# A change to a kernel

A Trainium2 kernel in raw Bass. Each change is traced through the code before it is run; then its result is given, and at the end why.

## The inputs

The reference program's inputs, by name, type and shape:

~~~text
x: float32 [8, 128, 256]
ctx_2048: float32 [8, 128, 256]
mask_BxS2_bk0: bool [8, 128]
mask_BxS2_ik0: int32 [8, 128]
g_xattn: float32 [2]
g_ffn: float32 [2]
L0_ffn_w1: float32 [1024, 256]
L0_ffn_w2: float32 [1024, 256]
L0_ffn_w3: float32 [256, 1024]
L1_xattn_Wq: float32 [256, 256]
L1_xattn_bq: float32 [256]
L1_xattn_Wk: float32 [256, 256]
L1_xattn_bk: float32 [256]
L1_xattn_Wv: float32 [256, 256]
L1_xattn_bv: float32 [256]
L1_xattn_Wo: float32 [256, 256]
L1_xattn_bo: float32 [256]
L1_xattn_ln_gamma: float32 [256]
L1_xattn_ln_beta: float32 [256]
L1_xattn_residual_scale: float32 []
L1_ffn_w_gate: float32 [1024, 256]
L1_ffn_w_up: float32 [1024, 256]
L1_ffn_w_down: float32 [256, 1024]
~~~

## The kernel

This version passes the check below. Parts that the changes do not touch are left out, as marked.

~~~python
import math
from contextlib import ExitStack
import concourse.bass as bass
from concourse import mybir
P = 128
NT = 8
D = 256
DC = D // P
FF = 1024
FC = FF // P
HALF = FF // 2
GS = 64
# ... lines 13 to 23 left out
NEG = 1e30
MAGIC = 1.5 * 2.0 ** 23
CLIP = 50.0
# ... lines 27 to 32 stand in the diff
I32 = mybir.dt.int32
ALU = mybir.AluOpType
ACT = mybir.ActivationFunctionType
AX = mybir.AxisListType
def live(u):
    return 0 <= u < NT
def need(eng, sem, value):
    if value > 0:
        eng.wait_ge(sem, value)
# ... lines 42 to 44 left out
def gated_block(nc, x, ctx, ctx_t, mask_b, mask_i, scalars, w0_in, w3_0, wqkvo, bq, bk, bv, bo,
                gamma, beta, w1_in, wd_1, ident_in, heads_in, out):
    with ExitStack() as stack:
        def sb(name, shape, dt=F32):
            return stack.enter_context(nc.sbuf_tensor(name, shape, dt))
        def sem(name):
            return stack.enter_context(nc.semaphore(name))
        X = sb("X", [P, NT, D])
# ... lines 53 to 61 stand in the diff
        TANHG = sb("TANHG", [P, 4])
        VG = sb("VG", [P, NT])
        ident = sb("ident", [P, P])
        HM = sb("HM", [P, HPC])
        ONES = sb("ONES", [P, P])
        WARM = sb("WARM", [P, 1])
# ... lines 68 to 74 stand in the diff
        WLO = sb("WLO", [P, 3, DC * FF], F32R)
        WQK = sb("WQK", [P, 4, DC, D])
        BQ = sb("BQ", [P, DC])
        BK = sb("BK", [P, DC])
# ... lines 79 to 95 left out
        SM = sb("SM", [P, 2, P])
        NMX = sb("NMX", [P, 2])
        EX = sb("EX", [P, 2, P])
        SUM = sb("SUM", [P, 2])
        RC = sb("RC", [P, 1])
        RR = sb("RR", [P, 1])
        ET = sb("ET", [P, 2, P])
# ... lines 103 to 105 left out
        XQ = sb("XQ", [P, 2, D])
        XQH = sb("XQH", [P, 2, DC, P], F32R)
        XQL = sb("XQL", [P, 2, DC, P], F32R)
# ... lines 109 to 114 stand in the diff
        HQH = sb("HQH", [P, FC, P], F32R)
        HQL = sb("HQL", [P, FC, P], F32R)
# ... lines 117 to 124 stand in the diff
        QM = sb("QM", [P, 2, DC, 2, P])
        PR = HBQ[:].rearrange("p (b a) n -> p b (a n)", b=2)
        RD = sb("RD", [P, P // 2])
        OT = sb("OT", [P, D])
# ... lines 129 to 133 left out
        HTH = SGN[:, 0, :].rearrange("p (c n) -> p c n", c=DC)
# ... lines 135 to 139 left out
        PB = [stack.enter_context(nc.psum_tensor(f"PB{i}", [P, 512], F32)) for i in range(8)]
        def sgn(m, c, a, b):
            return SGN[:, m, c * FF + a:c * FF + b]
        def sgn3(j):
            return SGN[:, 2, j * D:(j + 1) * D]
        def wcol(W, m, c, j):
            return W[:, m, c * FF + j * P:c * FF + (j + 1) * P]
# ... lines 147 to 150 left out
        def flat(W):
            return W[:].rearrange("p m n -> p (m n)")
        def head_at(h):
# ... lines 154 to 160 stand in the diff
        set_c = sem("set_c")
        set_q = sem("set_q")
        st_in, mv_in = sem("st_in"), sem("mv_in")
        st_done, mv_ready = sem("st_done"), sem("mv_ready")
        ve_ready, rstd_ready = sem("ve_ready"), sem("rstd_ready")
# ... lines 166 to 183 stand in the diff
            sem("d_" + n) for n in ("ln", "t", "hh", "hl", "gu", "sil", "g", "gh", "gl", "dn",
                                    "sum"))
        stored = sem("stored")
        block = stack.enter_context(nc.Block())
        @block.sync
        def _(sp):
            for part, ts in (("x", slice(0, NT // 2)), ("x2", slice(NT // 2, NT))):
                sp.dma_start(X[:, ts, :], x.rearrange("t p d -> p t d")[:, ts, :]
# ... lines 192 to 212 stand in the diff
            for i in range(NT // 2):
                sp.wait_ge(x_done, 2 * i + 3 * NT + 2)
                sp.dma_start(o[i], X[:, 2 * i:2 * i + 2, :]).then_inc(stored, 16)
            sp.wait_ge(stored, 16 * NT // 2)
        @block.gpsimd
        def _(pool):
            nc.gpsimd.memset(MHALF[:], -0.5).then_inc(set_pool, 1)
            nc.gpsimd.memset(ONES[:], 1.0).then_inc(set_pool, 1)
            nc.gpsimd.memset(V1[:], 0.0).then_inc(set_pool, 1)
            nc.gpsimd.memset(SEL[:], 0.0).then_inc(set_pool, 1)
            pool.wait_ge(set_pool, 4)
            for r in range(2 * CT4):
                nc.gpsimd.memset(SEL[:, r, r:r + 1], 1.0).then_inc(set_pool, 1)
            nc.gpsimd.memset(SEL[:, 0, 2 * CT4:], 1.0).then_inc(set_pool, 1)
# ... lines 227 to 230 left out
            pool.wait_ge(set_pool, 1)
# ... lines 232 to 237 left out
            pool.wait_ge(ld["ident"], 16)
# ... lines 239 to 281 left out
            def v_tile(t, p):
                for e in range(2):
                    need(pool, c_pv, t - 1)
                    nc.gpsimd.tensor_tensor(
# ... lines 286 to 290 left out
                        ALU.add).then_inc(c_v, 1)
            def step_c(t, p):
# ... lines 293 to 303 left out
                if live(t - 2):
                    pool.wait_ge(c_d1, t - 1)
                    nc.gpsimd.tensor_tensor(D2[:], D1[:], GAM[:], ALU.mult).then_inc(c_d2, 1)
                    pool.wait_ge(c_d2, t - 1)
                    pool.wait_ge(c_xb, t - 1)
                    nc.gpsimd.tensor_tensor(X[:, t - 2, :], X[:, t - 2, :], D2[:], ALU.add
                                            ).then_inc(x_done, 1)
                if live(t):
                    pool.wait_ge(ln_done, t + 1 + 2 * NT)
                    nc.gpsimd.tensor_tensor(X[:, t, :], X[:, t, :], BET[:], ALU.add
                                            ).then_inc(c_xb, 1)
            quantised_h(NT - 1, 1, 1)
# ... lines 316 to 322 stand in the diff
            pipeline(step_c, lag=3)
        @block.vector
        def _(dve):
            def stats_sum(t, p, m):
                dve.wait_ge(x_done, m + 1)
                nc.vector.bn_stats(ST[:, p, :], X[:, t, :]).then_inc(st_done, 1)
# ... lines 329 to 339 left out
            def norm(t, p, stage):
                n = t + stage * NT
                need(dve, xt_done, n - 1)
                if stage == 0:
                    dve.wait_ge(rstd_ready, 1 if t < NT // 2 else 2)
                else:
                    dve.wait_ge(rstd_ready, n - NT + 3)
                nc.vector.tensor_scalar(XH[:, p, :], X[:, t, :], MVS[:, bass.ds(t, 1), 0],
                                        RSTD[:, bass.ds(t, 1)], ALU.subtract, ALU.mult
                                        ).then_inc(ln_done, 1)
            for half in range(2):
                ts = range(half * NT // 2, (half + 1) * NT // 2)
                dve.wait_ge(ld[("x", "x2")[half]], 16)
                for t in ts:
                    nc.vector.bn_stats(STA[:, t, :], X[:, t, :]).then_inc(st_in, 1)
                for t in ts:
                    dve.wait_ge(st_in, t + 1)
                    nc.vector.bn_aggr(MVS[:, t, :], STA[:, t, :]).then_inc(mv_in, 1)
                dve.wait_ge(mv_in, ts[-1] + 1)
# ... lines 359 to 396 stand in the diff
                    norm(t + 2, p, 0)
                if live(t - 1):
                    dve.wait_ge(a_rc, 2 * t)
                    dve.wait_ge(a_ro, t)
                    nc.vector.scalar_tensor_tensor(
                        out=X[:, t - 1, :], in0=PB[7 - p][:, 0:D], scalar=RR[:],
                        in1=X[:, t - 1, :], op0=ALU.mult, op1=ALU.add).then_inc(x_done, 1)
                if live(t - 2):
                    stats_mean(t - 2, p, t - 2)
                if live(t - 1):
# ... lines 407 to 419 stand in the diff
                return buf.rearrange("p (g s) -> p g s", s=GS)
            def x_absmax(t, p):
                dve.wait_ge(ln_done, t + NT + 1)
                nc.vector.tensor_reduce(XSD[:, p, :], x_view(XH[:, p, :]), AX.X, ALU.max,
                                        apply_absolute_value=True).then_inc(b_xd, 1)
            def x_step(t, p):
                dve.wait_ge(b_xd, 5 * t + 1)
                nc.vector.tensor_scalar(XSD[:, p, :], XSD[:, p, :], Q_EPS, 1.0 / QB, ALU.max,
                                        ALU.mult).then_inc(b_xd, 1)
# ... lines 429 to 440 left out
            def x_quantised(t, p):
                dve.wait_ge(b_xd, 5 * t + 5)
                nc.vector.tensor_tensor(x_view(XQ[:, p, :]), x_view(XV[:]),
                                        XSD[:, p, :].unsqueeze(2).broadcast_to(x_groups),
                                        ALU.mult).then_inc(b_xq, 1)
# ... lines 446 to 467 left out
            def h_product(t, p, half):
# ... lines 469 to 471 left out
                nc.vector.scalar_tensor_tensor(
                    out=h_part(p, half), in0=PB[2 * half + 1][:], scalar=WSC[:, 1:2],
                    in1=SIL[:, half, :], op0=ALU.mult, op1=ALU.mult).then_inc(b_h, 1)
# ... lines 475 to 480 left out
            def h_step(t, p, half):
                dve.wait_ge(b_am, 2 * t + half + 1)
                nc.vector.tensor_scalar(HSD[:, p, h_groups(half)], HSD[:, p, h_groups(half)],
                                        Q_EPS, 1.0 / QB, ALU.max, ALU.mult).then_inc(b_sd, 1)
# ... lines 485 to 488 left out
            def update_b(u, p):
                dve.wait_ge(b_y, 2 * u + 2)
                nc.vector.scalar_tensor_tensor(
                    out=X[:, u, :], in0=PB[7][:, 0:D], scalar=WSC[:, 2:3], in1=X[:, u, :],
                    op0=ALU.mult, op1=ALU.add).then_inc(x_done, 1)
            def lo_h(u, k):
                dve.wait_ge(b_hh, 2 * u + k + 1)
                js = slice(4 * k, 4 * k + 4)
# ... lines 497 to 502 stand in the diff
                if quant:
                    norm(u, pu, 1)
# ... lines 505 to 533 left out
                    lo_x(u, pu)
                if live(t - 2):
# ... lines 536 to 547 stand in the diff
            nc.vector.tensor_tensor(BQM[:], BQ[:].unsqueeze(2).broadcast_to([P, DC, 2]),
                                    PAR[:].unsqueeze(1).broadcast_to([P, DC, 2]), ALU.mult
                                    ).then_inc(set_q, 1)
            nc.vector.tensor_scalar(SC_HI[:], MASKI[:], 0.5, None, ALU.is_gt).then_inc(set_dve, 1)
            nc.vector.tensor_scalar(RES[:], GATES[:, 4:5], 0.0, RES_MAX, ALU.max, ALU.min
                                    ).then_inc(set_dve, 1)
            dve.wait_ge(set_dve, n0 + 2)
            nc.vector.tensor_scalar(SC_HI[:], SC_HI[:], EXP_HI, EXP_LO, ALU.mult, ALU.max
                                    ).then_inc(set_dve, 1)
            nc.vector.tensor_scalar(BO[:], BO[:], RES[:], None, ALU.mult).then_inc(set_dve, 1)
            nc.vector.tensor_scalar(GAM[:], GAM[:], TANHG[:, 1:2], None, ALU.mult
                                    ).then_inc(set_dve, 1)
            nc.vector.tensor_scalar(BET[:], BET[:], TANHG[:, 1:2], None, ALU.mult
# ... lines 561 to 573 stand in the diff
            lo_h(NT - 1, 0)
            update_b(NT - 2, 0)
# ... lines 576 to 651 left out
            def update_d(g):
                for k in range(TPG):
# ... lines 654 to 656 left out
                    if k == 2:
                        dve.wait_ge(d_dn, FC * (g + 1))
                    nc.vector.scalar_tensor_tensor(
                        out=X[:, t, :], in0=down_bank(g, k), scalar=TANHG[:, 3:4],
                        in1=X[:, t, :], op0=ALU.mult, op1=ALU.add).then_inc(x_done, 1)
            for n in range(2, NG * FC):
# ... lines 663 to 670 left out
                if n >= FC and n % FC == 1:
                    update_d(n // FC - 1)
# ... lines 673 to 681 stand in the diff
                nc.scalar.activation(WARM[:], TANHG[:, 0:1], func).then_inc(set_act, 1)
                warm.count += 1
                act.wait_ge(set_act, warm.count)
            warm.count = 1
            def copy_ht(t, p, bank, ready, used, done, base=0):
                act.wait_ge(ready, t + base + 1)
# ... lines 688 to 704 stand in the diff
                    need(act, a_te, t - 1)
                    need(act, a_rc, 2 * t - 2)
                    nc.scalar.activation(EX[:, p, :], SM[:, p, :], ACT.Exp,
                                         bias=NMX[:, p:p + 1], accum_out=SUM[:, p:p + 1]
# ... lines 709 to 741 stand in the diff
                    act.wait_ge(ld["wd"], 16)
                s = bass.ds(t * D, D)
                nc.scalar.copy(WHI[:, :, s], WRAW[:, :, s]).then_inc(w_hi, 1)
            def q_out(t):
                act.wait_ge(set_q, 2)
                act.wait_ge(c_q, t + 1)
                need(act, c_s, 4 * (t - 1))
                for c in range(DC):
                    for e in range(2):
                        nc.scalar.activation(QM[:, t % 2, c, e, :],
                                             PB[4][:, D + c * P:D + (c + 1) * P], ACT.Identity,
                                             bias=BQM[:, c, e:e + 1], scale=PAR[:, e:e + 1]
                                             ).then_inc(c_qm, 1)
            def silu(t, half):
                act.wait_ge(b_gu, 2 * t + half + 1)
                need(act, b_h, 2 * t + half - 1)
                nc.scalar.activation(SIL[:, half, :], PB[2 * half][:], ACT.Silu,
                                     scale=WSC[:, 0:1]).then_inc(b_sil, 1)
            def round_h(t, p, half):
                h = HB[:, p, half * HALF:(half + 1) * HALF]
                act.wait_ge(b_v, 2 * t + half + 1)
                nc.scalar.activation(h, h, ACT.Copy, bias=MAGIC).then_inc(b_w, 1)
                act.wait_ge(b_w, 4 * t + 2 * half + 1)
                nc.scalar.activation(h, h, ACT.Copy, bias=-MAGIC).then_inc(b_w, 1)
            def hi_h(u, k):
                act.wait_ge(b_ht, 2 * u + k + 1)
                need(act, b_y, 2 * u + k - 1)
                nc.scalar.copy(HQH[:, 4 * k:4 * k + 4, :].rearrange("p c n -> p (c n)"),
                               PB[5 + k][:]).then_inc(b_hh, 1)
            def step_b(t, p):
                if live(t):
                    silu(t, 0)
                if live(t - 1):
                    round_h(t - 1, 1 - p, 1)
# ... lines 776 to 783 stand in the diff
                    round_h(t, p, 0)
# ... lines 785 to 798 stand in the diff
            hi_h(NT - 1, 0)
            q_out(0)
            hi_h(NT - 1, 1)
            def hi_d(u):
                act.wait_ge(d_t, u + 1)
                nc.scalar.copy(HTH[:, :, bass.ds(u * P, P)],
                               PB[6][:, D:2 * D].rearrange("p (c n) -> p c n", c=DC)
                               ).then_inc(d_hh, 1)
            def exp_c(t, p, b):
                act.wait_ge(c_s, 4 * t + b + 1)
                need(act, c_pv, t - 1)
                nc.scalar.activation(PR[:, p, b * 512:(b + 1) * 512], PB[b][:], ACT.Exp,
                                     scale=1.0 / math.sqrt(HD)).then_inc(c_ex, 1)
            def values_out(u):
                act.wait_ge(c_pv, u + 1)
                need(act, c_o, u)
                nc.scalar.copy(PV[:], PB[6][:, 0:D]).then_inc(c_pc, 1)
# ... lines 816 to 846 left out
            def hi_gu(n):
                act.wait_ge(d_g, n + 1)
                nc.scalar.copy(GUH[:, n % 2, :], GU[:, n % 2, :]).then_inc(d_gh, 1)
            warm(ACT.Silu)
            for n in range(NG * FC):
# ... lines 852 to 859 left out
                    hi_d(NT - 3)
                if n == 1:
# ... lines 862 to 867 stand in the diff
                for c in range(DC):
                    mm = nc.tensor.transpose(PB[bank][:, c * P:(c + 1) * P],
                                             src[:, c * P:(c + 1) * P], ident[:])
                mm.then_inc(done, 1)
            def xt_a(t, p):
                pe.wait_ge(ln_done, t + 1)
                need(pe, a_ht, t - 1)
# ... lines 875 to 881 stand in the diff
                                          start=(c == 0), stop=(c == DC - 1))
                mm.then_inc(a_sc, 1)
            def step_a(t, p):
                if live(t + 1):
# ... lines 886 to 893 stand in the diff
                if live(t):
                    pe.wait_ge(a_et, t + 1)
# ... lines 896 to 901 stand in the diff
            scores_a(0, 0)
            pe.wait_ge(ld["ctx"], 16)
            pipeline(step_a, lag=0)
            def transpose_xq(t, p):
                pe.wait_ge(b_xq, t + 1)
                need(pe, b_xl, t)
                transpose_x(XQ[:, p, :], 4, xt_done)
            def gate_up(t, p, half):
                need(pe, b_h, 2 * t + half - 1)
                a, b = half * HALF, (half + 1) * HALF
                for m in range(2):
                    for c in range(DC):
                        for k, part in enumerate((XQH, XQL)):
                            mm = nc.tensor.matmul(
                                PB[2 * half + m][:], part[:, p, c, :], sgn(m, c, a, b),
# ... lines 917 to 922 stand in the diff
                for j in range(4 * k, 4 * k + 4):
                    for i, part in enumerate((HQH, HQL)):
                        mm = nc.tensor.matmul(PB[7][:, 0:D], part[:, j, :], sgn3(j),
                                              start=(j == 0 and i == 0),
                                              stop=(j == FC - 1 and i == 1))
                mm.then_inc(b_y, 1)
            def transpose_hq(u, p, k):
                if u == 0:
# ... lines 931 to 961 stand in the diff
                    transpose_hq(t - 1, 1 - p, 0)
                if live(t - 2):
# ... lines 964 to 967 left out
                    gate_up(t, p, 1)
                if live(t + 1) and not (t == 0):
# ... lines 970 to 984 stand in the diff
                need(pe, c_qm, 4 * t)
                transpose_x(XH[:, p, :], 4, xt_done)
            def q(t, p):
                pe.wait_ge(c_ht, t + 1)
                for hc in range(DC):
                    for c in range(DC):
                        mm = nc.tensor.matmul(PB[4][:, D + hc * P:D + (hc + 1) * P],
                                              WQK[:, 0, c, hc * P:(hc + 1) * P], HT[:, p, c, :],
                                              start=(c == 0), stop=(c == DC - 1))
                mm.then_inc(c_q, 1)
            def head_sums(u, p):
                pe.wait_ge(c_p, u + 1)
                for c in range(DC):
                    for e in range(2):
                        for half in range(2):
                            r = (2 * c + e) * 2 + half
                            for j in range(CT4):
                                at = head_at(HPC * c + 2 * j + e) + half * (P // 2)
                                mm = nc.tensor.matmul(
# ... lines 1004 to 1006 left out
                mm.then_inc(c_dn, 1)
            def head_values(u, p):
                pe.wait_ge(c_v, 2 * u + 2)
                need(pe, c_pc, u)
                need(pe, d_hl, u - 2)
                for c in range(DC):
                    for e in range(2):
                        for j in range(CT4):
                            h = HPC * c + 2 * j + e
                            mm = nc.tensor.matmul(
# ... lines 1017 to 1019 left out
                mm.then_inc(c_pv, 1)
            def spread_sums(u):
                pe.wait_ge(c_rd, u + 1)
                for k in range(2 * DC):
                    at = D + k * (P // 2)
                    mm = nc.tensor.matmul(PB[7][:, at:at + P // 2], SPREAD[:, k, :], RD[:],
                                          start=True, stop=True)
                mm.then_inc(c_sp, 1)
            def delta(u):
                pe.wait_ge(c_o, u + 1)
                need(pe, c_de, u)
                for c in range(DC):
                    mm = nc.tensor.matmul(PB[5][:, 0:D], OT[:, c * P:(c + 1) * P],
                                          WQK[:, 3, c, :], start=(c == 0), stop=(c == DC - 1))
                mm.then_inc(c_dl, 1)
            def xd_t(u):
                pe.wait_ge(d_ln, u + 1)
                pe.wait_ge(c_pc, min(u + 3, NT))
                need(pe, d_hl, u)
                for c in range(DC):
                    mm = nc.tensor.transpose(PB[6][:, D + c * P:D + (c + 1) * P],
# ... lines 1041 to 1047 stand in the diff
                        rows = slice(HB32 * j, HB32 * (j + 1))
                        if c == 0:
                            need(pe, c_ex, 4 * t - 3 + j)
                        mm = nc.tensor.matmul(PB[j][:, 2 * c * P:2 * (c + 1) * P],
                                              KTA[rows, t, c, :], QM[rows, p, c, :, :],
                                              start=True, stop=True)
                        if c == DC - 1:
                            mm.then_inc(c_s, 1)
            def step_c(t, p):
                if live(t + 1):
                    q(t + 1, 1 - p)
                if t == 1:
                    pe.wait_ge(b_hl, 2 * NT)
                    pe.wait_ge(x_done, 2 * NT)
                    pe.wait_ge(set_spread, 2 * DC)
                if t == NT:
                    pe.wait_ge(c_ex, 4 * NT)
# ... lines 1065 to 1091 left out
            def gate_up_d(n):
# ... lines 1093 to 1098 left out
                for m in range(2):
                    terms = ((HTH, WHI), (HTL, WHI), (HTH, WLO))
                    for c in range(DC):
                        for i, (act_part, w_part) in enumerate(terms):
                            mm = nc.tensor.matmul(
# ... lines 1104 to 1107 left out
            def down_d(n):
# ... lines 1109 to 1113 left out
                for k in range(TPG):
                    ts = slice(k * P, (k + 1) * P)
                    terms = ((GUH, WHI), (GUH, WLO), (GUL, WHI))
                    for i, (act_part, w_part) in enumerate(terms):
                        mm = nc.tensor.matmul(
# ... lines 1119 to 1174 left out
~~~

## The check

Each version is built for the chip and then run in the instruction-level simulator with its race detector on. The run must end, and the outputs must be finite and agree with the reference within bounds. A version can fail by a data race, a semaphore race, a deadlock, NaN or inf, wrong values, a read of memory that it has not written, or a refusal by the build. The simulator fills memory that was never written with NaN and refuses most reads of bytes that still belong to an earlier tile. The race detector takes semaphore waits and drains, with what follows from them, as order. Queue order serves between TensorE's matmuls and transposes, except in the row-tile case below; on another engine it does not order a compute instruction's write after an earlier compute instruction's read, whatever the distance. It also counts as data races, when nothing orders them, two engines on one PSUM bank and 32-partition quadrant, reads included; two matmuls from different row tiles of one tiling mode into one bank and quadrant; and two Pool instructions in which different Q7 cores both read or both write the same 16 partitions, the cores being counted from each operand's start partition. A wait on an engine's compute instruction covers its earlier compute instructions. Most reads of SBUF or PSUM bytes last written under another tensor's name are refused, padding included.

## Change 1, to the kernel above

~~~diff
--- before.py
+++ after.py
@@ -27,6 +27,9 @@
 EXP_HI = math.exp(CLIP)
 EXP_LO = math.exp(-CLIP)
 RES_MAX = 0.3
+WARMUPS = 14
+KV_PARTS = (("k", 0), ("k", 1), ("v", 0), ("k", 2), ("v", 1), ("k", 3), ("v", 2), ("v", 3))
+KV_AT = (1, 2, 3, 4, 5, 6, 7, 8)
 F32 = mybir.dt.float32
 F32R = mybir.dt.float32r
 U8 = mybir.dt.uint8
@@ -53,9 +56,7 @@
         CTX = sb("CTX", [P, NT, D])
         CTXT = sb("CTXT", [P, DC, NT * P])
         MASK8 = sb("MASK8", [P, NT, P], U8)
-        MASKS = sb("MASKS", [P, 2, NT, P])
-        MASKF = MASKS[:, 0, :, :]
-        MASKB = MASKS[:, 1, :, :]
+        KTA = sb("KTA", [P, NT, DC, P])
         MASKI = sb("MASKI", [P, NT], I32)
         SC_HI = sb("SC_HI", [P, NT])
         GATES = sb("GATES", [P, 5])
@@ -68,7 +69,7 @@
         MHALF = sb("MHALF", [P, 1])
         WRAW = sb("WRAW", [P, 3, DC * FF])
         SGN = sb("SGN", [P, 3, DC * FF], F32R)
-        ABSP = sb("ABSP", [P, 3 * NT])
+        ABSP = sb("ABSP", [P, NT + 6])
         ABSS = sb("ABSS", [P, 3])
         WSC = sb("WSC", [P, 3])
         WHI = sb("WHI", [P, 3, DC * FF], F32R)
@@ -109,6 +110,7 @@
         SIL = sb("SIL", [P, 2, HALF])
         HBQ = sb("HBQ", [P, 4, FF])
         HB = HBQ[:, 0:2, :]
+        MASKB = HBQ[:, 3, :].rearrange("p (t n) -> p t n", t=NT)
         HSD = sb("HSD", [P, 2, FF // GS])
         HR = sb("HR", [P, 2, FF // GS])
         HQ = HBQ[:, 2:4, :]
@@ -117,8 +119,6 @@
         V1 = sb("V1", [P, 2, NH, HB32])
         SEL = sb("SEL", [P, 2 * CT4, HB32])
         SPREAD = sb("SPREAD", [P, 2 * DC, P])
-        KTA = MASKS[:].rearrange("p a t n -> p (a t n)").rearrange("p (t c n) -> p t c n", t=NT,
-                                                                    c=DC)
         VA = CTX
         PAR = sb("PAR", [P, 2])
         BQM = sb("BQM", [P, DC, 2])
@@ -154,7 +154,7 @@
             c, j, e = h // HPC, h % HPC // 2, h % 2
             return j * 4 * P + (2 * c + e) * P
         ld = {n: sem("ld_" + n) for n in ("x", "x2", "ctxt", "ctx", "mask", "small", "ident", "w0",
-                                          "w3", "qk", "bias", "w1", "wd")}
+                                          "w3", "qk", "kv", "bias", "w1", "wd")}
         set_act, set_dve, set_pool = sem("set_act"), sem("set_dve"), sem("set_pool")
         set_a = sem("set_a")
         set_spread = sem("set_spread")
@@ -166,18 +166,18 @@
         x_done = sem("x_done")
         ln_done = sem("ln_done")
         xt_done = sem("xt_done")
-        a_ht, a_sc, a_mk, a_mb, a_mx = (sem("a_" + n) for n in ("ht", "sc", "mk", "mb", "mx"))
+        a_ht, a_sc, a_mk, a_mx = (sem("a_" + n) for n in ("ht", "sc", "mk", "mx"))
         a_ex, a_te, a_et, a_ro, a_rc = (sem("a_" + n) for n in ("ex", "te", "et", "ro", "rc"))
         w_sgn, w_abs, w_abs1 = sem("w_sgn"), sem("w_abs"), sem("w_abs1")
         w_hi, w_lo = sem("w_hi"), sem("w_lo")
-        wsum, wsc = sem("wsum"), sem("wsc")
+        wsum, wsc, wsum3, wsc3 = sem("wsum"), sem("wsc"), sem("wsum3"), sem("wsc3")
         (b_xd, b_xq, b_xh, b_xl, b_gu, b_sil, b_h, b_am, b_sd, b_r, b_v, b_w, b_hq, b_ht, b_hh,
          b_hl, b_y) = (sem("b_" + n) for n in ("xd", "xq", "xh", "xl", "gu", "sil", "h", "am",
                                                "sd", "r", "v", "w", "hq", "ht", "hh", "hl", "y"))
-        (c_kv, c_kt, c_va, c_v, c_ht, c_q, c_qm, c_s, c_ex, c_p, c_dn,
+        (c_kv, c_kvo, c_v, c_ht, c_q, c_qm, c_s, c_ex, c_p, c_dn,
          c_pv, c_pc, c_rd, c_sp, c_o, c_dl, c_de, c_st, c_mv, c_nm, c_ve, c_r2, c_of, c_d1, c_d2,
          c_xb) = (
-            sem("c_" + n) for n in ("kv", "kt", "va", "v", "ht", "q", "qm",
+            sem("c_" + n) for n in ("kv", "kvo", "v", "ht", "q", "qm",
                                     "s", "ex", "p", "dn", "pv", "pc", "rd", "sp", "o", "dl", "de",
                                     "st", "mv", "nm", "ve", "r2", "of", "d1", "d2", "xb"))
         (d_ln, d_t, d_hh, d_hl, d_gu, d_sil, d_g, d_gh, d_gl, d_dn, d_sum) = (
@@ -192,21 +192,29 @@
                              ).then_inc(ld[part], 16)
             sp.dma_start(CTXT[:], ctx_t.rearrange("c p n -> p c n")).then_inc(ld["ctxt"], 16)
             sp.dma_start(CTX[:], ctx.rearrange("t p d -> p t d")).then_inc(ld["ctx"], 16)
-            sp.dma_start(WRAW[:, 0:2, :].rearrange("p m (c n) -> p m c n", c=DC),
-                         w0_in.rearrange("m c p n -> p m c n")).then_inc(ld["w0"], 16)
-            sp.dma_start(WRAW[:, 2, :].rearrange("p (j n) -> p j n", j=FC),
-                         w3_0.rearrange("j p n -> p j n")).then_inc(ld["w3"], 16)
+            sp.dma_start(WQK[:, 1:3, :, :], wqkvo.rearrange("m c p n -> p m c n")[:, 1:3, :, :]
+                         ).then_inc(ld["kv"], 16)
             sp.dma_start(MASKI[:], mask_i).then_inc(ld["bias"], 16)
             for dst, src in ((BV[:], bv), (BO[:], bo), (GAM[:], gamma), (BET[:], beta)):
                 sp.dma_start(dst, src.partition_broadcast(P)).then_inc(ld["bias"], 16)
             for dst, src in ((BQ[:], bq), (BK[:], bk), (HM[:], heads_in)):
                 sp.dma_start(dst, src).then_inc(ld["bias"], 16)
-            sp.dma_start(WQK[:], wqkvo.rearrange("m c p n -> p m c n")).then_inc(ld["qk"], 16)
+            for m in range(2):
+                sp.dma_start(WRAW[:, m, :].rearrange("p (c n) -> p c n", c=DC),
+                             w0_in.rearrange("m c p n -> p m c n")[:, m, :, :]
+                             ).then_inc(ld["w0"], 16)
+            sp.dma_start(WRAW[:, 2, :].rearrange("p (j n) -> p j n", j=FC),
+                         w3_0.rearrange("j p n -> p j n")).then_inc(ld["w3"], 16)
+            for m in (0, 3):
+                sp.dma_start(WQK[:, m, :, :], wqkvo.rearrange("m c p n -> p m c n")[:, m, :, :]
+                             ).then_inc(ld["qk"], 16)
             sp.wait_ge(w_sgn, NT)
-            sp.wait_ge(w_abs, NT)
+            sp.wait_ge(w_abs, 4)
             sp.wait_ge(w_abs1, NT)
             sp.dma_start(WRAW[:, 0:2, :].rearrange("p m (c n) -> p m c n", c=DC),
                          w1_in.rearrange("m c p n -> p m c n")).then_inc(ld["w1"], 16)
+            sp.wait_ge(w_sgn, NT + 2)
+            sp.wait_ge(w_abs, 6)
             sp.dma_start(WRAW[:, 2, :].rearrange("p (j n) -> p j n", j=FC),
                          wd_1.rearrange("j p n -> p j n")).then_inc(ld["wd"], 16)
             o = out.rearrange("(i b) p d -> i p b d", b=2)
@@ -316,7 +324,7 @@
             w_lo_slice(NT - 1)
             pool.wait_ge(set_c, 1)
             pool.wait_ge(set_pool, 3)
-            pool.wait_ge(c_va, NT)
+            pool.wait_ge(c_kvo, len(KV_PARTS))
             v_tile(0, 0)
             rstd(NT - 2, 2 * NT - 2)
             rstd(NT - 1, 2 * NT - 1)
@@ -359,38 +367,37 @@
                 th = slice(ts[0], ts[-1] + 1)
                 nc.vector.tensor_scalar(MVS[:, th, 1], MVS[:, th, 1], LN_EPS, None, ALU.add
                                         ).then_inc(ve_ready, 1)
-            norm(0, 0, 0)
-            norm(1, 1, 0)
-            dve.wait_ge(ld["mask"], 16)
-            nc.vector.tensor_copy(MASKF, MASK8[:]).then_inc(set_dve, 1)
-            dve.wait_ge(set_dve, 1)
-            nc.vector.tensor_scalar(MASKB, MASKF, -1.0, NEG, ALU.add, ALU.mult
-                                    ).then_inc(set_dve, 1)
-            nc.vector.tensor_reduce(VG[:], MASKF, AX.X, ALU.max).then_inc(set_dve, 1)
-            dve.wait_ge(set_dve, 3)
-            dve.wait_ge(set_act, 1)
-            nc.vector.tensor_scalar(VG[:], VG[:], TANHG[:, 0:1], None, ALU.mult
-                                    ).then_inc(set_a, 1)
+                if half == 0:
+                    norm(0, 0, 0)
+                    norm(1, 1, 0)
+                    dve.wait_ge(ld["mask"], 16)
+                    nc.vector.tensor_scalar(MASKB, MASK8[:], -1.0, NEG, ALU.add, ALU.mult
+                                            ).then_inc(set_dve, 1)
+            def valid_gate():
+                dve.wait_ge(set_dve, 1)
+                nc.vector.tensor_reduce(VG[:], MASKB, AX.X, ALU.max).then_inc(set_dve, 1)
+                dve.wait_ge(set_dve, 2)
+                dve.wait_ge(set_act, 1)
+                nc.vector.tensor_scalar(VG[:], VG[:], -0.5, TANHG[:, 0:1], ALU.is_gt, ALU.mult
+                                        ).then_inc(set_a, 1)
             def step_a(t, p):
                 if live(t):
                     dve.wait_ge(a_sc, t + 1)
                     need(dve, a_ex, t - 1)
                     nc.vector.scalar_tensor_tensor(
                         out=SM[:, p, :], in0=PB[2 + p][:, 0:P], scalar=1.0 / math.sqrt(D),
-                        in1=MASKF[:, t, :], op0=ALU.mult, op1=ALU.mult).then_inc(a_mk, 1)
+                        in1=MASKB[:, t, :], op0=ALU.mult, op1=ALU.add).then_inc(a_mk, 1)
                 if live(t - 1):
                     dve.wait_ge(a_ex, t)
                     nc.vector.reciprocal(RC[:], SUM[:, 1 - p:2 - p]).then_inc(a_rc, 1)
-                if live(t):
-                    dve.wait_ge(a_mk, t + 1)
-                    nc.vector.tensor_tensor(SM[:, p, :], SM[:, p, :], MASKB[:, t, :], ALU.add
-                                            ).then_inc(a_mb, 1)
                 if live(t - 1):
                     dve.wait_ge(a_rc, 2 * t - 1)
+                    if t == 1:
+                        dve.wait_ge(set_a, 1)
                     nc.vector.tensor_tensor(RR[:], RC[:], VG[:, bass.ds(t - 1, 1)], ALU.mult
                                             ).then_inc(a_rc, 1)
                 if live(t):
-                    dve.wait_ge(a_mb, t + 1)
+                    dve.wait_ge(a_mk, t + 1)
                     nc.vector.tensor_reduce(NMX[:, p:p + 1], SM[:, p, :], AX.X, ALU.max,
                                             negate=True).then_inc(a_mx, 1)
                 if live(t + 2):
@@ -407,13 +414,15 @@
                     stats_sum(t - 1, 1 - p, t - 1)
                 if live(t - 2):
                     stats_eps(t - 2, t - 2)
-                if t == 1:
+                if t == 0:
+                    valid_gate()
+                if t == 3:
                     dve.wait_ge(ld["w0"], 16)
-                if live(t - 2):
-                    nc.vector.tensor_reduce(ABSP[:, bass.ds(t - 2, 1)],
-                                            WRAW[:, 0, bass.ds((t - 2) * D, D)], AX.X, ALU.add,
-                                            apply_absolute_value=True).then_inc(w_abs1, 1)
-            dve.wait_ge(set_a, 1)
+                for k in {3: (0, 1), 4: (2, 3), 5: (4, 5), 6: (6,), 7: (7,)}.get(t, ()):
+                    nc.vector.tensor_reduce(ABSP[:, k:k + 1], WRAW[:, 0, k * D:(k + 1) * D],
+                                            AX.X, ALU.add, apply_absolute_value=True
+                                            ).then_inc(w_abs1, 1)
+            dve.wait_ge(set_dve, 1)
             pipeline(step_a, lag=0)
             x_groups = [P, D // GS, GS]
             def x_view(buf):
@@ -497,6 +506,10 @@
                 nc.vector.tensor_tensor(HQL[:, js, :].rearrange("p c n -> p (c n)"), PB[5 + k][:],
                                         HQH[:, js, :].rearrange("p c n -> p (c n)").bitcast(F32),
                                         ALU.subtract).then_inc(b_hl, 1)
+            def down_scale():
+                dve.wait_ge(wsum3, 2)
+                nc.vector.tensor_scalar(WSC[:, 2:3], PB[7][:, D:D + 1], 1.0 / (D * FF),
+                                        TANHG[:, 2:3], ALU.mult, ALU.mult).then_inc(wsc3, 1)
             def step_b(t, p):
                 u, pu = t + 1, 1 - p
                 quant = live(u) and not (t == 0)
@@ -536,12 +549,19 @@
                     stats_eps(t - 2, t - 2 + NT)
                 if live(t - 1):
                     lo_h(t - 1, 1)
+                if t == 0:
+                    dve.wait_ge(w_abs, 6)
+                    nc.vector.tensor_reduce(ABSS[:, 2:3], ABSP[:, NT + 4:NT + 6], AX.X, ALU.add
+                                            ).then_inc(wsum3, 1)
+                if t == 1:
+                    down_scale()
             dve.wait_ge(w_abs1, NT)
-            dve.wait_ge(w_abs, NT)
-            nc.vector.tensor_reduce(ABSS[:], ABSP[:].rearrange("p (m n) -> p m n", m=3), AX.X,
-                                    ALU.add).then_inc(wsum, 1)
+            dve.wait_ge(w_abs, 4)
+            nc.vector.tensor_reduce(ABSS[:, 0:1], ABSP[:, 0:NT], AX.X, ALU.add).then_inc(wsum, 1)
+            nc.vector.tensor_reduce(ABSS[:, 1:2], ABSP[:, NT:NT + 4], AX.X, ALU.add
+                                    ).then_inc(wsum, 1)
             dve.wait_ge(ld["bias"], 16 * 8)
-            n0 = 3
+            n0 = 2
             nc.vector.tensor_reduce(PAR[:], HM[:].rearrange("p (j e) -> p e j", e=2), AX.X,
                                     ALU.add).then_inc(set_q, 1)
             dve.wait_ge(set_q, 1)
@@ -561,13 +581,10 @@
                                     ).then_inc(set_c, 1)
             dve.wait_ge(set_dve, n0 + 5)
             quant_x(1, 1)
-            dve.wait_ge(wsum, 2)
-            nc.vector.tensor_scalar(WSC[:], PB[5][:, 0:3], 1.0 / (D * FF), None, ALU.mult
+            dve.wait_ge(wsum, 3)
+            nc.vector.tensor_scalar(WSC[:, 0:2], PB[5][:, 0:2], 1.0 / (D * FF), None, ALU.mult
                                     ).then_inc(wsc, 1)
             dve.wait_ge(wsc, 1)
-            nc.vector.tensor_scalar(WSC[:, 2:3], WSC[:, 2:3], TANHG[:, 2:3], None, ALU.mult
-                                    ).then_inc(wsc, 1)
-            dve.wait_ge(wsc, 2)
             pipeline(step_b, lag=0)
             norm(0, 0, 2)
             norm(1, 1, 2)
@@ -673,9 +690,9 @@
             update_d(NG - 1)
         @block.scalar
         def _(act):
+            act.dma_start(GATES[:], scalars.partition_broadcast(P)).then_inc(ld["small"], 16)
+            act.dma_start(MASK8[:], mask_b.partition_broadcast(P)).then_inc(ld["mask"], 16)
             act.dma_start(ident[:], ident_in).then_inc(ld["ident"], 16)
-            act.dma_start(MASK8[:], mask_b.partition_broadcast(P)).then_inc(ld["mask"], 16)
-            act.dma_start(GATES[:], scalars.partition_broadcast(P)).then_inc(ld["small"], 16)
             act.wait_ge(ld["small"], 16)
             nc.scalar.activation(TANHG[:], GATES[:, 0:4], ACT.Tanh).then_inc(set_act, 1)
             def warm(func):
@@ -688,17 +705,37 @@
                 need(act, used, t - 1)
                 nc.scalar.copy(HT[:, p, :, :].rearrange("p c n -> p (c n)"), PB[bank][:, 0:D]
                                ).then_inc(done, 1)
-            def sign_slice(t):
-                s = bass.ds(t * 3 * D, 3 * D)
+            def sign_slice(k):
+                s = bass.ds(k * 2 * D, 2 * D)
                 nc.scalar.activation(flat(SGN)[:, s], flat(WRAW)[:, s], ACT.Sign
                                      ).then_inc(w_sgn, 1)
-            def abs_slice(t):
-                for k in range(2):
-                    chunk = 2 * t + k
-                    s = bass.ds((NT + chunk) * D, D)
-                    mm = nc.scalar.activation(flat(WHI)[:, s], flat(WRAW)[:, s], ACT.Abs,
-                                              accum_out=ABSP[:, bass.ds(NT + chunk, 1)])
-                mm.then_inc(w_abs, 1)
+            def abs_slice(k):
+                s = bass.ds(DC * FF + k * 2 * D, 2 * D)
+                nc.scalar.activation(flat(WHI)[:, s], flat(WRAW)[:, s], ACT.Abs,
+                                     accum_out=ABSP[:, NT + k:NT + k + 1]).then_inc(w_abs, 1)
+            def sign_w3(k):
+                if k == 0:
+                    act.wait_ge(ld["w3"], 16)
+                s = slice(k * FF, (k + 1) * FF)
+                nc.scalar.activation(SGN[:, 2, s], WRAW[:, 2, s], ACT.Sign).then_inc(w_sgn, 1)
+            def abs_w3(k):
+                s = slice(k * FF, (k + 1) * FF)
+                nc.scalar.activation(WHI[:, 2, s], WRAW[:, 2, s], ACT.Abs,
+                                     accum_out=ABSP[:, NT + 4 + k:NT + 5 + k]).then_inc(w_abs, 1)
+            def kv_out(n):
+                b, (what, i) = 4 + n % 2, KV_PARTS[n]
+                act.wait_ge(c_kv, n + 1)
+                if n == 0:
+                    act.wait_ge(ld["bias"], 16 * 8)
+                if what == "k":
+                    hc, g = i % DC, i // DC
+                    nc.scalar.activation(KTA[:, 4 * g:4 * g + 4, hc, :],
+                                         PB[b][:].rearrange("p (t n) -> p t n", t=4),
+                                         ACT.Identity, bias=BK[:, hc:hc + 1]).then_inc(c_kvo, 1)
+                else:
+                    nc.scalar.copy(VA[:, 2 * i:2 * i + 2, :],
+                                   PB[b][:].rearrange("p (t n) -> p t n", t=2)
+                                   ).then_inc(c_kvo, 1)
             def step_a(t, p):
                 if live(t):
                     act.wait_ge(a_mx, t + 1)
@@ -709,33 +746,31 @@
                                          ).then_inc(a_ex, 1)
                     act.wait_ge(a_te, t + 1)
                     need(act, a_ro, t - 1)
-                    nc.scalar.copy(ET[:, p, :], PB[4 + p][:, 0:P]).then_inc(a_et, 1)
+                    nc.scalar.copy(ET[:, p, :], PB[2 + p][:, P:2 * P]).then_inc(a_et, 1)
                 if live(t + 2):
                     copy_ht(t + 2, p, p, xt_done, a_sc, a_ht)
-                if t == 1:
+                if t == 3:
                     act.wait_ge(ld["w0"], 16)
-                if t == 2:
-                    act.wait_ge(ld["w3"], 16)
-                if live(t - 1):
+                    for k in range(3):
+                        sign_slice(k)
+                if t == 4:
+                    act.wait_ge(ld["w0"], 32)
+                if t - 1 in KV_AT:
+                    kv_out(KV_AT.index(t - 1))
+                if t >= 4:
                     sign_slice(t - 1)
-                    abs_slice(t - 1)
+                    abs_slice(t - 4)
             copy_ht(0, 0, 0, xt_done, a_sc, a_ht)
             copy_ht(1, 1, 1, xt_done, a_sc, a_ht)
             pipeline(step_a, lag=0)
+            kv_out(6)
             sign_slice(NT - 1)
+            kv_out(7)
             def hi_x(t, p):
                 act.wait_ge(xt_done, t + NT + 1)
                 need(act, b_gu, 2 * (t - 1))
                 nc.scalar.copy(XQH[:, p, :, :].rearrange("p c n -> p (c n)"), PB[4][:, 0:D]
                                ).then_inc(b_xh, 1)
-            def kv_out(t):
-                act.wait_ge(c_kv, t + 1)
-                for c in range(DC):
-                    nc.scalar.activation(KTA[:, bass.ds(t, 1), c, :],
-                                         PB[5][:, c * P:(c + 1) * P].unsqueeze(1),
-                                         ACT.Identity, bias=BK[:, c:c + 1]).then_inc(c_kt, 1)
-                nc.scalar.copy(VA[:, bass.ds(t, 1), :], PB[5][:, D:2 * D].unsqueeze(1)
-                               ).then_inc(c_va, 1)
             def hi_slice(t):
                 if t == 0:
                     act.wait_ge(ld["w1"], 16)
@@ -776,8 +811,12 @@
                     hi_h(t - 1, 0)
                 if live(t):
                     if t == 0:
+                        sign_w3(1)
                         hi_x(1, 1)
                     silu(t, 1)
+                if t == 0:
+                    abs_w3(0)
+                    abs_w3(1)
                 if live(t + 1) and not (t == 0):
                     hi_x(t + 1, 1 - p)
                 if live(t):
@@ -785,14 +824,13 @@
                 if live(t - 1):
                     hi_h(t - 1, 1)
                 if live(t):
-                    kv_out(t)
                     hi_slice(t)
             hi_x(0, 0)
-            abs_slice(NT - 1)
             warm(ACT.Silu)
+            sign_w3(0)
             act.wait_ge(ld["bias"], 16 * 8)
-            act.wait_ge(a_mb, NT)
-            act.wait_ge(wsc, 2)
+            act.wait_ge(a_mk, NT)
+            act.wait_ge(wsc, 1)
             pipeline(step_b, lag=0)
             copy_ht(0, 0, 4, xt_done, c_q, c_ht, 2 * NT)
             round_h(NT - 1, 1, 1)
@@ -862,6 +900,9 @@
                     centred(NT - 1)
         @block.tensor
         def _(pe):
+            pe.wait_ge(set_pool, 2)
+            for _ in range(WARMUPS):
+                nc.tensor.matmul(PB[7][:, 0:P], ONES[:], ONES[:], start=True, stop=True)
             pe.wait_ge(ld["ident"], 16)
             pe.wait_ge(set_pool, 2 * CT4 + 5)
             def transpose_x(src, bank, done):
@@ -875,7 +916,7 @@
                 transpose_x(XH[:, p, :], p, xt_done)
             def scores_a(t, p):
                 pe.wait_ge(a_ht, t + 1)
-                need(pe, a_mk, t - 1)
+                need(pe, a_et, t - 1)
                 for c in range(DC):
                     mm = nc.tensor.matmul(PB[2 + p][:, 0:P], HT[:, p, c, :],
                                           CTXT[:, c, bass.ds(t * P, P)],
@@ -886,8 +927,7 @@
                     scores_a(t + 1, 1 - p)
                 if live(t):
                     pe.wait_ge(a_ex, t + 1)
-                    need(pe, a_et, t - 1)
-                    nc.tensor.transpose(PB[4 + p][:, 0:P], EX[:, p, :], ident[:]
+                    nc.tensor.transpose(PB[2 + p][:, P:2 * P], EX[:, p, :], ident[:]
                                         ).then_inc(a_te, 1)
                 if live(t + 2):
                     xt_a(t + 2, p)
@@ -896,6 +936,27 @@
                     need(pe, x_done, t - 1)
                     nc.tensor.matmul(PB[6 + p][:, 0:D], ET[:, p, :], CTX[:, t, :],
                                      start=True, stop=True).then_inc(a_ro, 1)
+                if t in KV_AT:
+                    kv(KV_AT.index(t))
+            def kv(n):
+                b, (what, i) = 4 + n % 2, KV_PARTS[n]
+                if n == 0:
+                    pe.wait_ge(ld["kv"], 16)
+                need(pe, c_kvo, n - 1)
+                if what == "k":
+                    hc, g = i % DC, i // DC
+                    for c in range(DC):
+                        mm = nc.tensor.matmul(PB[b][:], WQK[:, 1, c, hc * P:(hc + 1) * P],
+                                              CTXT[:, c, g * 512:(g + 1) * 512],
+                                              start=(c == 0), stop=(c == DC - 1))
+                else:
+                    for k in range(2):
+                        for c in range(DC):
+                            mm = nc.tensor.matmul(
+                                PB[b][:, k * D:(k + 1) * D],
+                                CTXT[:, c, (2 * i + k) * P:(2 * i + k + 1) * P],
+                                WQK[:, 2, c, :], start=(c == 0), stop=(c == DC - 1))
+                mm.then_inc(c_kv, 1)
             xt_a(0, 0)
             xt_a(1, 1)
             pe.wait_ge(ld["ctxt"], 16)
@@ -917,6 +978,9 @@
                                 start=(c == 0 and k == 0), stop=(c == DC - 1 and k == 1))
                 mm.then_inc(b_gu, 1)
             def down_b(u, k):
+                if u == 0 and k == 0:
+                    pe.wait_ge(w_sgn, NT + 2)
+                    pe.wait_ge(wsc3, 1)
                 if k == 0:
                     need(pe, x_done, u + NT)
                 pe.wait_ge(b_hl, 2 * u + k + 1)
@@ -931,31 +995,23 @@
                     pe.wait_ge(x_done, NT)
                 pe.wait_ge(b_hq, 2 * u + k + 1)
                 need(pe, b_hl, 2 * u - 1 + k)
-                if k == 0:
-                    pe.wait_ge(c_va, u + 1)
                 for j in range(4):
                     at = (4 * k + j) * P
                     mm = nc.tensor.transpose(PB[5 + k][:, j * P:(j + 1) * P],
                                              HQ[:, p, at:at + P], ident[:])
                 mm.then_inc(b_ht, 1)
-            def kv(t, p):
-                need(pe, b_hl, 2 * t - 1)
-                for hc in range(DC):
-                    for c in range(DC):
-                        nc.tensor.matmul(PB[5][:, hc * P:(hc + 1) * P],
-                                         WQK[:, 1, c, hc * P:(hc + 1) * P], CTXT[:, c, t * P:(t + 1) * P],
-                                         start=(c == 0), stop=(c == DC - 1))
-                for c in range(DC):
-                    mm = nc.tensor.matmul(PB[5][:, D:2 * D], CTXT[:, c, t * P:(t + 1) * P], WQK[:, 2, c, :],
-                                          start=(c == 0), stop=(c == DC - 1))
-                mm.then_inc(c_kv, 1)
             def step_b(t, p):
                 if live(t):
                     pe.wait_ge(b_xl, t + 1)
                     gate_up(t, p, 0)
+                if t == 1:
+                    pe.wait_ge(wsum3, 1)
+                    nc.tensor.matmul(PB[7][:, D:D + 1], ONES[:], ABSS[:, 2:3], start=True,
+                                     stop=True).then_inc(wsum3, 1)
                 if t == 0:
-                    pe.wait_ge(wsum, 1)
-                    nc.tensor.matmul(PB[5][:, 0:3], ONES[:], ABSS[:], start=True, stop=True
+                    pe.wait_ge(wsum, 2)
+                    pe.wait_ge(c_kvo, 8)
+                    nc.tensor.matmul(PB[5][:, 0:2], ONES[:], ABSS[:, 0:2], start=True, stop=True
                                      ).then_inc(wsum, 1)
                     pe.wait_ge(wsc, 1)
                 if live(t - 1):
@@ -970,15 +1026,15 @@
                     transpose_xq(t + 1, 1 - p)
                 if live(t - 1):
                     transpose_hq(t - 1, 1 - p, 1)
-                if live(t):
-                    kv(t, p)
                 if live(t - 1):
                     down_b(t - 1, 0)
+            kv(7)
             pe.wait_ge(a_et, NT)
+            pe.wait_ge(c_kvo, 7)
             transpose_xq(0, 0)
             pe.wait_ge(w_sgn, NT)
             pe.wait_ge(a_mk, NT)
-            pe.wait_ge(ld["qk"], 16)
+            pe.wait_ge(ld["qk"], 32)
             pipeline(step_b, lag=0)
             def xt_c(t, p):
                 pe.wait_ge(ln_done, t + 1 + 2 * NT)
@@ -1041,7 +1097,6 @@
                                              XD[:, c * P:(c + 1) * P], ident[:])
                 mm.then_inc(d_t, 1)
             def scores(t, p):
-                pe.wait_ge(c_kt, DC * (t + 1))
                 for c in range(DC):
                     pe.wait_ge(c_qm, 4 * t + 2 * (c + 1))
                     for j in range(CT4):
~~~

### Trace

1. Inventory, in diff order.
 - Constants WARMUPS, KV_PARTS, KV_AT.
 - MASKS (8 KiB per partition) becomes KTA (8 KiB). MASKB becomes a view of HBQ[:,3]. ABSP shrinks to 14 columns.
 - Semaphores kv, kvo, wsum3 and wsc3 appear; a_mb, c_kt and c_va go.
 - SP: WQK and w0 loads are split and reordered; the w1 and wd waits change.
 - Pool: waits for c_kvo.
 - DVE: mask, valid gate, step_a, ABSP slices, down_scale, WSC.
 - ACT: load order, sign/abs slices, kv_out, ET copy from PB[2+p].
 - PE: warmups, scores_a wait, transposes into PB[2+p], kv in step_a on PB[4]/PB[5], wsum and wsum3 matmuls, removal of the old kv.

2. Space. KTA takes 2*8... that is, 8*2*128*4 = 8192 bytes, and MASKS took 2*8*128*4 = 8192 bytes. ABSP shrinks, so growth is nil.

3. Mask values. MASKB = (MASK8 - 1)*1e30 gives 0 or -1e30. SM = score/16 + MASKB. A masked score is absorbed by -1e30, so a fully masked row is uniform as before. VG takes the maximum, tests > -0.5 and multiplies by TANHG: 1 or 0 times the gate. The operands are legal on VectorE. set_dve counts 1 (MASKB) and 2 (VG reduce), and n0 = 2 agrees. RR at t=1 waits set_a 1. The values close.

4. Does MASKB outlive its bytes in HBQ[:,3]? HQ uses them in phase B. ACT waits a_mk NT before its step_b and PE waits it too. The last DVE mask read therefore precedes the h chain, which is fed through gate_up, silu and the product. Closed on printed lines.

5. Bank PB[2+p]. scores_a(t+1) needs a_et >= t, so tile t-1, the previous user of that bank, has been copied by ACT. Its DVE read came before a_mx, a_ex, a_te and a_et. The transpose of tile t waits a_ex t+1, which follows the DVE read of the same bank. No two engines meet there. The columns are disjoint and no accumulation group is open when `start` is set again.

6. kv trips. The phase-A calls after the pipeline (kv(7), kv_out(6), kv_out(7), sign_slice(7)) match t = 0..7.
 - PE: kv(0) at t=1, kv(2) at t=3, kv(6) at t=7, then kv(7).
 - ACT: kv_out(0) at t=2, kv_out(5) at t=7, then 6 and 7.
 - `need(pe, c_kvo, n - 1)` frees bank 4 + n%2 from part n-2.
 - Part n=2 (v,0) overwrites CTX tiles 0 and 1 after c_kv 3, when PE has issued read-outs 0..3 earlier in its order. n=4 overwrites tiles 2, 3 after t=5; n=6 overwrites 4, 5 after t=7; n=7 overwrites 6, 7.
 - A key part writes four tiles of KTA with N=512, one bank.
 
 All close. The phase-B wsum matmul in PB[5] waits c_kvo 8, and transpose_xq(0,0) in PB[4] waits c_kvo 7.

7. Sums. ABSP columns 0..7 are written by DVE at t=3..7: 2+2+2+1+1 = 8. Columns 8..11 come from abs_slice(0..3), and 12, 13 from abs_w3. wsum is raised twice by DVE, then by PE, which waited for 2; consumers wait 3. wsum3 goes 1 (DVE), then 2 (PE). Both have ordered increments. wsc3 gates down_b(0,0), so DVE's read of PB[7] precedes the down matmul. The earlier phase-A reads of PB[7] are on DVE before its wsum3 increment, which PE awaits.

8. Deadlock at t=1 of phase B? DVE lo_h(0,1) needs hi_h(0,1), which needs transpose_hq(0,1), printed before down_b(0,0) on PE. Then down_scale raises wsc3. ABSS[2] needs w_abs 6, from ACT's abs_w3 at t=0. The wd load needs w_sgn 10 and w_abs 6, both issued before hi_slice(0). No cycle.

9. The w0 load. SP now issues:
 `for m in range(2): sp.dma_start(WRAW[:, m, :]..., ...).then_inc(ld["w0"], 16)`.
 Two DMAs run back to back with no wait between them, 32 increments in all. At t=3 DVE does `dve.wait_ge(ld["w0"], 16)` and then reads WRAW[:,0,0:256] and onward. ACT likewise waits 16 and reads sign slices 0..2, flat columns 0..1535 of m=0. ACT waits for 32 only at t=4; DVE never does in the printed lines. Can 16 be reached without the m=0 load being complete?

10. Each DMA spreads over up to 16 engines that each post +1. The m=0 load can have 15 engines done while one finished engine of m=1 supplies the sixteenth count. The Trainium skill's DMA page (DMA: Bandwidth & Descriptors) states exactly this hazard for two DMAs in flight that share a semaphore, and says that completion is not FIFO per issuing engine. So different increments can meet the wait of 16. Does anything else order the two? SP has only `dma_start` calls between them. Nothing closes it.

11. Comparison with other shared semaphores. ld["qk"] is raised twice, but PE waits 32, the full total. ld["bias"] has eight DMAs and its waits are 16*8. The x loads have separate semaphores x and x2. ld["kv"] has one DMA. Only w0 is waited for at a partial total.

12. First-met weighing. The partial wait on ld["w0"] is in the program on every schedule and is read as a semaphore race. Its consequence would be an unordered WRAW read against the m=0 write, but the ambiguous wait itself is the first fault. The bank, kv and scale changes trace clean. The forecast is a report of a semaphore race on ld["w0"], with a small chance that the detector takes same-queue DMA increments as ordered.

Verdict before the run: it fails with a semaphore race (chance of passing: 14 in 100).

### Result

The version failed with a semaphore race.

~~~text
SemaphoreRace: DVE (I-482) waits for semaphore $107 ld_w0 >= 16, which can be met by SP (I-65) (incremented it to 16) and also by SP (I-66) (incremented it to 32): on hardware the wait may pass after either.
~~~

## Trying a fix

Steps 9 and 10 found this fault: I-65 and I-66 are SP's two WRAW loads, m=0 and m=1, both raising $107 ld_w0, and I-482 is DVE's wait for 16 at t=3. A repair can make each count name one load; a second semaphore does so while keeping the early start on m=0. ACT's wait for 16 shares the slip.

~~~diff
--- before.py
+++ after.py
@@ -155,5 +155,5 @@
             return j * 4 * P + (2 * c + e) * P
         ld = {n: sem("ld_" + n) for n in ("x", "x2", "ctxt", "ctx", "mask", "small", "ident", "w0",
-                                          "w3", "qk", "kv", "bias", "w1", "wd")}
+                                          "w0u", "w3", "qk", "kv", "bias", "w1", "wd")}
         set_act, set_dve, set_pool = sem("set_act"), sem("set_dve"), sem("set_pool")
         set_a = sem("set_a")
@@ -203,5 +203,5 @@
                 sp.dma_start(WRAW[:, m, :].rearrange("p (c n) -> p c n", c=DC),
                              w0_in.rearrange("m c p n -> p m c n")[:, m, :, :]
-                             ).then_inc(ld["w0"], 16)
+                             ).then_inc(ld[("w0", "w0u")[m]], 16)
             sp.dma_start(WRAW[:, 2, :].rearrange("p (j n) -> p j n", j=FC),
                          w3_0.rearrange("j p n -> p j n")).then_inc(ld["w3"], 16)
@@ -755,5 +755,5 @@
                         sign_slice(k)
                 if t == 4:
-                    act.wait_ge(ld["w0"], 32)
+                    act.wait_ge(ld["w0u"], 16)
                 if t - 1 in KV_AT:
                     kv_out(KV_AT.index(t - 1))
~~~

Each load now has its own semaphore. DVE and ACT at t=3 read only m=0 and wait for all 16 of ld["w0"]; ACT waits for ld["w0u"] at t=4, before its first m=1 slice. SP's w1 reload still follows through w_sgn, w_abs and w_abs1. One semaphore more is a small cost. The printed waits on qk and bias take full totals. The remaining risk is a second fault that the stopped run hid, perhaps in left-out lines. Chance of passing: 82 in 100.

The patched version passed the check.

The pass confirms that each wait of 16 now has one load behind it, in the simulator only, as the patched version was not run on a chip. The patch cures the fault: the early start on m=0 stays, and no extra order is added. It gives up nothing of the change beyond one more semaphore. The second fault that the forecast allowed for did not show, and the printed lines show no other place to mend.

## Why change 1 failed

The rule comes from the Trainium skill's DMA page: each engine posts its own +1, so two DMAs in flight on one semaphore can fill a wait below their total early. Before the change, one DMA filled both matrices, so 16 was the full total.

A chip could read stale weights into the signs and absolute sums, a hazard that the same page reports as observed on trn2; this kernel was not run on a chip.

The trace in hindsight. The trace's forecast was right, and steps 9 and 10 decided it. Recounted: the three sign slices cover 1536 of the 2048 columns of m=0, `w_sgn` reaches 8 in phase A, and `ld["bias"]` has eight DMAs. The pass of the patched version bears out, for the simulator, what steps 3 to 8 conclude about mask, banks, kv order, sums and deadlock. Step 4 leaned on the h chain, and step 6 on `pipeline`, parts of which are left out. Step 12's doubt about same-queue increments is settled by the message: the detector does not take them as ordered.

To carry over. When one DMA is split into several that increment the same semaphore, check every wait on it: with nothing ordering the DMAs, a wait below their full total proves no particular one has landed, even on one queue.
